# Moving DVE operands of the pair-merging and degree one-hot stages from SBUF to PSUM, and replacing the replicated bf16 iota table with a broadcast fp32 one

A Trainium2 kernel in raw Bass, reviewed for correctness before it was run.

## The reference

~~~python
import numpy as np
import jax
import jax.numpy as jnp
def _softmax(x, axis=-1):
    return jax.nn.softmax(x, axis=axis)
def _gelu(x):
    return jax.nn.gelu(x, approximate=True)
def _silu(x):
    return jax.nn.silu(x)
def _sigmoid(x):
    return jax.nn.sigmoid(x)
def _layernorm(x, axis=-1, eps=1e-05):
    m = jnp.mean(x, axis=axis, keepdims=True)
    v = jnp.var(x, axis=axis, keepdims=True)
    return (x - m) / jnp.sqrt(v + eps)
def _scatter_add(tgt, idx, src, axis=0):
    return tgt.at[idx].add(src)
def _segment_sum(src, seg, n):
    return jax.ops.segment_sum(src, seg, n)
kernel_name = 'mk_gnn_ffn_d1_gnn_r8_dd4e93'
def setup_inputs(seed: int=0):
    np.random.seed(seed)
    _w = jnp.asarray
    def _rec_inputs():
        import jax
        import jax.numpy as jnp
        _gk = jax.random.key(seed)
        x = -0.0003713 + 1 * jax.random.normal(jax.random.fold_in(_gk, 1), (6250, 256), jnp.float32)
        src = jax.random.randint(jax.random.fold_in(_gk, 2), (100000,), 0, 6250, jnp.int32)
        dst = jax.random.randint(jax.random.fold_in(_gk, 3), (100000,), 0, 6250, jnp.int32)
        _o = jnp.argsort(dst, stable=True)
        src = src[_o]
        dst = dst[_o]
        edge_weight = jax.random.uniform(jax.random.fold_in(_gk, 12), (100000,), jnp.float32, 0.0, 0.999999)
        return (x, src, dst, edge_weight)
    x, src, dst, edge_weight = _rec_inputs()
    def _L0_gnn_setup():
        import jax, jax.numpy as jnp
        import numpy as np
        N = 6250
        D = 256
        E = 200000
        BN_EPS = 1e-05
        def gcn_conv(x, src, dst, w, W, b, n):
            xw = x @ W
            deg = jax.ops.segment_sum(w, dst, num_segments=n)
            dinv = jnp.where(deg > 0, jax.lax.rsqrt(deg), 0.0)
            norm = dinv[src] * w * dinv[dst]
            out = jax.ops.segment_sum(xw[src] * norm[:, None], dst, num_segments=n)
            return out + b
        key = jax.random.key(seed)
        ks = jax.random.split(key, 9)
        x = jax.random.normal(ks[0], (N, D), dtype=jnp.float32)
        edge_index = jax.random.randint(ks[1], (2, E), 0, N, dtype=jnp.int64)
        edge_weight = jax.random.uniform(ks[2], (E,), dtype=jnp.float32)
        s = 1.0 / np.sqrt(D)
        W1 = jax.random.uniform(ks[3], (D, D), minval=-s, maxval=s, dtype=jnp.float32)
        b1 = jnp.zeros((D,), dtype=jnp.float32)
        W2 = jax.random.uniform(ks[4], (D, D), minval=-s, maxval=s, dtype=jnp.float32)
        b2 = jnp.zeros((D,), dtype=jnp.float32)
        gamma = jnp.ones((D,), dtype=jnp.float32)
        beta = jnp.zeros((D,), dtype=jnp.float32)
        return {'x': x, 'edge_index': edge_index, 'edge_weight': edge_weight, 'W1': W1, 'b1': b1, 'W2': W2, 'b2': b2, 'gamma': gamma, 'beta': beta}
    _L0_gnn_all = _L0_gnn_setup()
    _L0_gnn_in = {k: v for k, v in _L0_gnn_all.items() if k in ('W1', 'b1', 'W2', 'b2', 'gamma', 'beta')}
    del _L0_gnn_all
    def _L0_ffn_setup():
        import jax, jax.numpy as jnp
        import numpy as np
        B, T, D, H, E = (16, 512, 256, 512, 8)
        key = jax.random.key(seed)
        ks = jax.random.split(key, 5)
        x = jax.random.normal(ks[0], (B, T, D), dtype=jnp.float32)
        gate_w = jax.random.normal(ks[1], (D, E), dtype=jnp.float32) * 0.02
        gate_b = jnp.zeros((E,), dtype=jnp.float32)
        W1 = jax.random.normal(ks[2], (E, D, H), dtype=jnp.float32) * 0.02
        b1 = jnp.zeros((E, H), dtype=jnp.float32)
        W2 = jax.random.normal(ks[3], (E, H, D), dtype=jnp.float32) * 0.02
        b2 = jnp.zeros((E, D), dtype=jnp.float32)
        return {'x': x, 'gate_w': gate_w, 'gate_b': gate_b, 'W1': W1, 'b1': b1, 'W2': W2, 'b2': b2}
    _L0_ffn_all = _L0_ffn_setup()
    _L0_ffn_in = {k: v for k, v in _L0_ffn_all.items() if k in ('gate_w', 'gate_b', 'W1', 'b1', 'W2', 'b2')}
    del _L0_ffn_all
    return {'x': x, 'src': src, 'dst': dst, 'edge_weight': edge_weight, 'L0_gnn_W1': _L0_gnn_in['W1'], 'L0_gnn_b1': _L0_gnn_in['b1'], 'L0_gnn_W2': _L0_gnn_in['W2'], 'L0_gnn_b2': _L0_gnn_in['b2'], 'L0_gnn_gamma': _L0_gnn_in['gamma'], 'L0_gnn_beta': _L0_gnn_in['beta'], 'L0_ffn_gate_w': _L0_ffn_in['gate_w'], 'L0_ffn_gate_b': _L0_ffn_in['gate_b'], 'L0_ffn_W1': _L0_ffn_in['W1'], 'L0_ffn_b1': _L0_ffn_in['b1'], 'L0_ffn_W2': _L0_ffn_in['W2'], 'L0_ffn_b2': _L0_ffn_in['b2']}
def reference(x, src, dst, edge_weight, L0_gnn_W1, L0_gnn_b1, L0_gnn_W2, L0_gnn_b2, L0_gnn_gamma, L0_gnn_beta, L0_ffn_gate_w, L0_ffn_gate_b, L0_ffn_W1, L0_ffn_b1, L0_ffn_W2, L0_ffn_b2):
    import jax
    import jax.numpy as jnp
    def _L0_gnn_ref(x, edge_index, edge_weight, W1, b1, W2, b2, gamma, beta):
        import jax, jax.numpy as jnp
        import numpy as np
        N = 6250
        D = 256
        E = 200000
        BN_EPS = 1e-05
        def gcn_conv(x, src, dst, w, W, b, n):
            xw = x @ W
            deg = jax.ops.segment_sum(w, dst, num_segments=n)
            dinv = jnp.where(deg > 0, jax.lax.rsqrt(deg), 0.0)
            norm = dinv[src] * w * dinv[dst]
            out = jax.ops.segment_sum(xw[src] * norm[:, None], dst, num_segments=n)
            return out + b
        n = x.shape[0]
        loop = jnp.arange(n, dtype=edge_index.dtype)
        src = jnp.concatenate([edge_index[0], loop])
        dst = jnp.concatenate([edge_index[1], loop])
        w = jnp.concatenate([edge_weight, jnp.ones((n,), dtype=edge_weight.dtype)])
        identity = x
        out = gcn_conv(x, src, dst, w, W1, b1, n)
        out = jax.nn.relu(out)
        out = gcn_conv(out, src, dst, w, W2, b2, n)
        mean = out.mean(axis=0)
        var = out.var(axis=0)
        out = (out - mean) * jax.lax.rsqrt(var + BN_EPS) * gamma + beta
        out = out + identity
        return jax.nn.relu(out)
    def _L0_ffn_ref(x, gate_w, gate_b, W1, b1, W2, b2):
        import jax, jax.numpy as jnp
        import numpy as np
        B, T, D, H, E = (16, 512, 256, 512, 8)
        Bb, Tt, Dd = x.shape
        Ee = gate_w.shape[1]
        xf = x.reshape(-1, Dd)
        N = xf.shape[0]
        logits = xf @ gate_w + gate_b
        probs = jax.nn.softmax(logits, axis=-1)
        top2_vals, top2_idx = jax.lax.top_k(probs, 2)
        cw = jnp.zeros((N, Ee), dtype=xf.dtype).at[jnp.arange(N)[:, None], top2_idx].add(top2_vals)
        def step(acc, params):
            w1, bb1, w2, bb2, we = params
            h = jax.nn.gelu(xf @ w1 + bb1, approximate=False)
            y = h @ w2 + bb2
            return (acc + we[:, None] * y, None)
        out, _ = jax.lax.scan(step, jnp.zeros_like(xf), (W1, b1, W2, b2, cw.T))
        return out.reshape(Bb, Tt, Dd)
    edge_index = jnp.stack([src, dst])
    x = x + _L0_gnn_ref(_layernorm(x, axis=-1), edge_index, edge_weight, L0_gnn_W1, L0_gnn_b1, L0_gnn_W2, L0_gnn_b2, L0_gnn_gamma, L0_gnn_beta)
    x = x + _L0_ffn_ref(_layernorm(x, axis=-1)[None], L0_ffn_gate_w, L0_ffn_gate_b, L0_ffn_W1, L0_ffn_b1, L0_ffn_W2, L0_ffn_b2)[0]
    return x
_drawn_inputs = setup_inputs
def setup_inputs(seed=0):
    import zlib
    import numpy as np
    out = dict(_drawn_inputs(seed))
    spreads = {'L0_gnn_b1': (0.0, 0.1),
     'L0_gnn_b2': (0.0, 0.8),
     'L0_gnn_gamma': (1.0, 0.2),
     'L0_gnn_beta': (0.0, 0.1),
     'L0_ffn_gate_b': (0.0, 0.739),
     'L0_ffn_b1': (0.0, 0.8),
     'L0_ffn_b2': (0.0, 0.538)}
    factors = {'L0_ffn_gate_w': 3.429, 'L0_ffn_W1': 4.916, 'L0_ffn_W2': 4.621}
    for name, (base, spread) in spreads.items():
        noise = np.random.default_rng([zlib.crc32(name.encode()), seed]).standard_normal(out[name].shape)
        drawn = base * np.exp(spread * noise) if base else spread * noise
        out[name] = jnp.asarray(drawn.astype(out[name].dtype))
    for name, factor in factors.items():
        out[name] = (out[name] * factor).astype(out[name].dtype)
    return out
~~~

## The kernel before

This version passed the check below.

Parts that the change does not touch are left out, as marked.

~~~python
from contextlib import ExitStack, contextmanager
import concourse.bass as bass
from concourse import mybir
F32 = mybir.dt.float32
I32 = mybir.dt.int32
BF16 = mybir.dt.bfloat16
ALU = mybir.AluOpType
ACT = mybir.ActivationFunctionType
AX_X = mybir.AxisListType.X
P = 128
CH = 7
GT = 14
OH = 8
WIN = 448
DG = 16
BG = 4
RW = 256
HALO = 48
MAXIN = 40
DQ = 7
KEY = 8192
ASLOTS = 7
XSLOTS = 8
XLEAD = 6
SLACK = 80
SCALED = 4
HOTS = 3
LN_EPS = 1e-05
BN_EPS = 1e-05
# ... lines 30 to 44 left out
def gnn_ffn(nc, x, src, dst, edge_weight, g_W1, g_b1, g_W2, g_b2, g_gamma, g_beta,
            gate_w, gate_b, e_W1, e_b1, e_W2, e_b2, out):
    N, D = x.shape
    E = src.shape[0]
    NX, _, H = e_W1.shape
    KC = D // P
    HC = H // P
    NT = -(-N // P)
    TAIL = N - (NT - 1) * P
    NP = NT * P
    NCH = NT // CH
    ET = -(-E // (P * 2 * GT)) * 2 * GT
    NG = ET // GT
    RB = -(-(ET + 2 * GT) // P)
    EC = RB * P
    EFULL = E // P // P
    EROWS = E // P - EFULL * P
    EREST = E - (EFULL * P + EROWS) * P
    NW = NP // WIN
    FT = (2 * N + NX * (P - 1)) // P
    assert NT == NCH * CH and NP == NW * WIN and EFULL == RB - 1 and ET % (2 * OH) == 0 and KC == 2
    NB = DG // BG
    DT = DG * GT
    DR = DT * P // RW
    BW = BG * P
    CELLS = NB * NP * BW
    UNITS = NB * NT
    PACE = GT * P * N // E
    GG = NG - DG
    assert NG % (2 * DQ) == 0 and DQ * GT * P <= 2 * GT * D + 2 * GT * P + ASLOTS * BG * P
    RH = HALO + RW + HALO
    HW = RW // 2
# ... lines 77 to 79 left out
    pairs = nc.dram_tensor("pair_weights", (CELLS + DT * P, 1), F32, kind="Internal").ap()
    y_tab = [nc.dram_tensor(f"conv{n}_rows", (NP, D), F32, kind="Internal").ap() for n in range(2)]
    rows_x = nc.dram_tensor("rows_for_experts", (NP + P, D + 4), F32, kind="Internal").ap()
    with ExitStack() as ctx:
        def sb(name, cols, dt=F32):
            return ctx.enter_context(nc.sbuf_tensor(name, [P, cols], dt))
        def sem(name):
            return ctx.enter_context(nc.semaphore(name))
        X = sb("X", NT * D)
        ACC = sb("ACC", KC * NP)
        arena = sb("arena", NX * (KC * H + HC * D))
        acc = ACC[:, :].rearrange("p (c n) -> p c n", c=KC)
        edge_row = [arena[:, n * EC:(n + 1) * EC] for n in range(8)]
        src_row, dst_row, w_row = edge_row[0].bitcast(I32), edge_row[1].bitcast(I32), edge_row[2]
        src_rowf, dst_rowf = edge_row[3], edge_row[4]
        dst_lo, dst_hi, dint = edge_row[5], edge_row[6], edge_row[7].bitcast(I32)
        at = 2 * GT * D
        G = arena[:, 0:at]
        S = arena[:, at:at + 2 * GT * P]
# ... lines 99 to 106 left out
        rows_at = at + ASLOTS * BW
        src_h, dst_h, w_h, key_h = [arena[:, rows_at + n * RH:rows_at + (n + 1) * RH] for n in range(4)]
        src_h, dst_h = src_h.bitcast(I32), dst_h.bitcast(I32)
        sum_rows = arena[:, rows_at:rows_at + 2 * D]
        assert 2 * D <= 4 * RH
        rows_at += 4 * RH
        cell_at, spare_at = [arena[:, rows_at + n * DT:rows_at + (n + 1) * DT] for n in range(2)]
        assert rows_at + 2 * DT <= NX * (KC * H + HC * D)
        LO = arena[:, at:at + 2 * OH * P]
        at += 2 * OH * P
        HI = arena[:, at:at + 2 * OH * NT]
        w1s = arena[:, 0:4 * KC * H]
        w2e = arena[:, NX * KC * H:NX * (KC * H + HC * D)]
        at = 0
        def early(cols, dt=F32):
            nonlocal at
            n = cols if dt == F32 else cols // 2
            at += n
            return ACC[:, at - n:at].bitcast(dt) if dt != F32 else ACC[:, at - n:at]
        lob = arena[:, 0:DQ * GT * P].bitcast(BF16)
        iota_b = early(GT * P, BF16)
        lo_b, second = early(EC, BF16), early(EC, BF16)
        w_part = [early(EC, BF16) for _ in range(3)]
        w_rest = early(EC)
        w_split = early(6 * ET, BF16)
        w_group = early(2 * DQ * 6 * GT, BF16)
        sums = w_rest[:, 0:6 * (NG + 2 * DQ)]
        deg_cols, deg_rows, tile_is = early(2 * NG), early(P), early(NT)
        tile_col = early(2)
        tile_i = early(NG).bitcast(I32)
        tile_f = early(2 * NG)
        eq8 = early(8 * (HALO + RW), BF16)
        had8 = early(8 * RW, BF16)
        had, had_f = early(RW, BF16), early(RW)
        int_f = early(2 * RH)
        assert at <= KC * NP
        at = 0
# ... lines 144 to 149 left out
        DX = D + 4
        T8 = NT * NX
        XN = late(2 * CH * DX)
        prob, sel1, sel2, sA, sB = [late(T8) for _ in range(5)]
        pos, texp_f, texp_i, tile_past = late(2 * NT), late(FT), late(FT, I32), late(FT)
        choice = late(4 * NT)
        tile_b = late(2 * NT, BF16)
        pos_i = prob[:, 0:2 * NT].bitcast(I32)
        pos_lo, pos_hi = [prob[:, n * NT:(n + 1) * NT].bitcast(BF16) for n in (2, 3)]
        slot_i = prob[:, 4 * NT:4 * NT + FT].bitcast(I32)
        ffn_at = at
        hot_lo = [late(CH * P, BF16) for _ in range(HOTS)]
# ... lines 162 to 173 left out
        assert 2 * CH * D <= 4 * EC
        base_f, base_i = sb("base_f", NG), sb("base_i", NG, I32)
        bad, bad2, flag_i = sb("bad", 4), sb("bad2", 4), sb("flag_i", 4, I32)
        gstg = sb("gstg", 2, I32)
        iota = sb("iota", WIN)
        offs = sb("offs", NW)
        dcol = sb("dcol", NW)
# ... lines 181 to 196 left out
        mean_b, scale_b = sb("mean_b", D), sb("scale_b", D)
        b1rows, sd_b = ln, ln[:, 0:D]
        z_sum, sq_sum = tmp[:, 0:D], tmp[:, D:2 * D]
        shift_b, b2_shifted = scale_b, mean_b
        cell_i, cell_w = mean_b[:, 0:DT].bitcast(I32), scale_b[:, 0:DT]
        red, cw1, cw2 = sb("red", NT), sb("cw1", NT), sb("cw2", NT)
        valid = sb("valid", NT)
        nmean, ssq = valid, red
        cap, capx, endx = sb("cap", NX), sb("capx", NX), sb("endx", NX)
        cap_i = sb("cap_i", NX, I32)
        wab, wcol = sb("wab", 4), sb("wcol", 4)
        dscr = sb("dscr", 1)
        psum = ctx.enter_context(nc.psum_tensor("psum", [P, 8, 512], F32))
        def bank(b, cols, n=1):
            return psum[:, b:b + n, :].rearrange("p b f -> p (b f)")[:, 0:cols]
        ld_edges, ld_const, ld_exp = sem("ld_edges"), sem("ld_const"), sem("ld_exp")
        ld_x = [sem(f"ld_x{n}") for n in range(NCH)]
        pads_set = sem("pads_set")
        spare_zeroed = sem("spare_zeroed")
        consts_set, pool_chain = sem("consts_set"), sem("pool_chain")
        dve_chain, act_chain = sem("dve_chain"), sem("act_chain")
        edge_f, edges_turned = sem("edge_f"), sem("edges_turned")
        dstT_set, base_bc, bad_set, bad_sum, flag_set = [sem(n) for n in ("dstT_set", "base_bc", "bad_set", "bad_sum", "flag_set")]
        b1_turned = sem("b1_turned")
        oh_free, hi_ready, deg_done = sem("oh_free"), sem("hi_ready"), sem("deg_done")
        var_set, sd_set, sc_set = sem("var_set"), sem("sd_set"), sem("sc_set")
        lob_ready, deg_summed, deg_spread, deg_turned = [sem(n) for n in ("lob_ready", "deg_summed", "deg_spread", "deg_turned")]
        moments_set, y_ready, y0_act, y0_dve = [sem(n) for n in ("moments_set", "y_ready", "y0_act", "y0_dve")]
        self_turned, self_added = sem("self_turned"), sem("self_added")
        ld_rows, cells_at = sem("ld_rows"), sem("cells_at")
        pairs_summed, pairs_turned, cells_set = sem("pairs_summed"), sem("pairs_turned"), sem("cells_set")
# ... lines 228 to 261 left out
        LOADS = 9
        ROW_LOADS = 8
        BEFORE = (21, 0)
        assert BEFORE[0] % ASLOTS == 0 and NT % ASLOTS == 0 and (UNITS - BEFORE[0]) % ASLOTS == 0
        SETS = -(-NT // 4)
        PER_GROUP = ((6, 1), (16, 3))
        TURN_LAG = 3
# ... lines 269 to 304 left out
        FINISH = [finish_of(layer) for layer in range(2)]
        SLOT_CH = [(NCH + 1) // 2, NCH // 2]
        FFN_TURNS = (FT - 2) // XSLOTS
        Y_DVE = 4
        SUM_TURN = 2
        def sliding(row, at, n, step, width):
            a = row[:, at:at + 1]
            return bass.AP(a.tensor, a.offset, [a.ap[0], [step, n], [1, width]])
# ... lines 313 to 333 left out
        with nc.Block() as block:
            @block.sync
            def _(sp):
# ... lines 337 to 347 left out
                for a, r in ((src, src_h), (dst, dst_h)):
                    rows = a[0:(DR + 1) * RW].rearrange("(p e) -> p e", e=RW)
                    sp.dma_start(r[0:DR, HALO:HALO + RW], rows[0:DR, :]).then_inc(ld_rows, 16)
                    sp.dma_start(r[0:DR, HALO + RW:RH], rows[1:DR + 1, 0:HALO]).then_inc(ld_rows, 16)
                    sp.dma_start(r[1:DR, 0:HALO], rows[0:DR - 1, RW - HALO:RW]).then_inc(ld_rows, 16)
                rows = edge_weight[0:DR * RW].rearrange("(p e) -> p e", e=RW)
                sp.dma_start(w_h[0:DR, HALO:HALO + RW], rows).then_inc(ld_rows, 16)
                sp.dma_start(w_h[0:DR - 1, HALO + RW:RH], rows[1:DR, 0:HALO]).then_inc(ld_rows, 16)
                def load_x():
                    for c in range(NCH):
# ... lines 358 to 363 left out
                for b in range(NB):
                    if b == 1:
                        load_x()
                    sp.dma_start(pairs[b * NP * BW:(b + 1) * NP * BW, :].rearrange("(p r c) o -> p r (c o)", p=P, c=D),
                                 zeros[:, :].unsqueeze(1).broadcast_to([P, NP * BW // (P * D), D])).then_inc(filled[b], 16)
                sp.dma_start(rows_x[NP:NP + P, 0:D], zeros[:, :]).then_inc(spare_zeroed, 16)
                sp.dma_start(rows_x[NP:NP + P, D:DX], zeros[:, 0:DX - D]).then_inc(spare_zeroed, 16)
# ... lines 371 to 425 left out
                def first_weights(n):
# ... lines 427 to 429 left out
                    sp.dma_start(w1s[:, n % 4 * KC * H:(n % 4 + 1) * KC * H].rearrange("p (c h) -> p c h", c=KC),
                                 e_W1[bass.ds(e, 1), :, :].rearrange("e (c p) h -> p (e c) h", p=P)).then_inc(w1_in[n % 4], 16)
                sp.wait_ge(b1_turned, 2)
                for n in range(3):
# ... lines 434 to 436 left out
                for u in range(4):
                    sp.wait_ge(added_out[u], 16 * len(range(u, FT, 4)))
            @block.gpsimd
            def _(pool):
                chain = Chain(pool, pool_chain)
                g = nc.gpsimd
                g.iota(iota[:, :], [[1, WIN]], base=0, channel_multiplier=0, allow_small_or_imprecise_dtypes=True)
                g.iota(offs[:, :], [[-WIN, NW]], base=0, channel_multiplier=0, allow_small_or_imprecise_dtypes=True)
                g.iota(rank8[:, :], [[-1, NX]], base=NX, channel_multiplier=0, allow_small_or_imprecise_dtypes=True)
                g.iota(place[:, :], [[0, 1]], base=0, channel_multiplier=1, allow_small_or_imprecise_dtypes=True)
                g.iota(spare[:, :], [[0, 1]], base=NP + P, channel_multiplier=1, allow_small_or_imprecise_dtypes=True)
                g.iota(tile_at[:, :], [[P, FT]], base=0, channel_multiplier=0, allow_small_or_imprecise_dtypes=True)
                g.memset(ident[:, :], 0.0)
                g.memset(before[:, :], 0.0)
                g.memset(ones[:, :], 1.0)
                g.iota(iota_b.rearrange("p (n t) -> p n t", t=GT), [[1, P], [0, GT]], base=0, channel_multiplier=0,
                       allow_small_or_imprecise_dtypes=True)
                chain(g.memset(not_pad[:, :], 0.0))
                g.affine_select(out=ident[:, :], in_=ident[:, :], compare_op=ALU.not_equal, fill=1.0, base=0,
                                pattern=[[-1, P]], channel_multiplier=1)
                g.affine_select(out=before[:, :], in_=before[:, :], compare_op=ALU.is_ge, fill=1.0, base=0,
                                pattern=[[-1, P]], channel_multiplier=1)
                g.iota(cell_at.rearrange("p (b k t) -> p b k t", b=NB, t=GT), [[NP * BW // P, NB], [1, BG], [0, GT]], base=0,
                       channel_multiplier=0, allow_small_or_imprecise_dtypes=True)
                g.iota(spare_at, [[P, DT]], base=0, channel_multiplier=1,
                       allow_small_or_imprecise_dtypes=True).then_inc(cells_at, 1)
                g.affine_select(out=not_pad[:, :], in_=not_pad[:, :], compare_op=ALU.is_gt, fill=-1.0, base=TAIL,
                                pattern=[[0, P]], channel_multiplier=-1).then_inc(consts_set, 1)
                def take_turn(sem_turn, n, at=0):
                    pool.wait_ge(sem_turn, n)
                    g.tensor_tensor(turns[:, at:at + 1], zeros[:, 0:1], zeros[:, 1:2], ALU.add).then_inc(sem_turn, 1)
                pool.sem_inc(gen_turn, 1)
# ... lines 469 to 471 left out
                with pool.If(general == 0):
                    for b in range(NB):
                        pool.wait_ge(filled[b], 16)
                        for h in range(2):
                            pool.wait_ge(cells_set, h + 1)
                            for r in range(b * BG * GT // 2, (b + 1) * BG * GT // 2):
                                t = h * DR + r
                                pool.indirect_dma_start(pairs, bass.IndirectOffsetOnAxis(cell_i[:, t:t + 1], 0),
                                                        cell_w[:, t:t + 1], None).then_inc(paired[b], 16)
                pool.wait_ge(src_ready, 1)
                pool.wait_ge(sc_set, 1)
                for layer in range(2):
                    for n in range(2):
                        pool.wait_ge(y_stored[n], 16 * SLOT_CH[n] * (layer + 1))
                    with pool.If(general == 0):
                        for k in range(GG):
# ... lines 488 to 491 left out
                            for j in range(GT):
                                n, t = k % 2 * GT + j, (DG + k) * GT + j
                                pool.indirect_dma_start(
                                    G[:, n * D:(n + 1) * D], None, y_tab[layer],
                                    bass.IndirectOffsetOnAxis(srcT[:, t:t + 1], 0)).then_inc(gathered[n // 2], 16)
                    with pool.Else():
                        with pool.Fori(0, ET) as i:
                            pool.wait_ge(gen_staged, i + (ET * layer + 1))
                            take_turn(gen_turn, i + (ET * layer + 1))
                            pool.indirect_dma_start(
                                G[:, 0:D], None, y_tab[layer],
                                bass.IndirectOffsetOnAxis(gstg[:, 0:1], 0)).then_inc(gen_gathered, 16)
                pool.wait_ge(bn_set, 1)
                for c in range(NCH):
# ... lines 506 to 516 left out
                g.iota(tile_b.rearrange("p (k t) -> p k t", k=2), [[0, 2], [1, NT]], base=1, channel_multiplier=0,
                       allow_small_or_imprecise_dtypes=True).then_inc(iota7_set, 1)
                pool.wait_ge(choice_set, 1)
                for c in range(NCH):
# ... lines 521 to 531 left out
                for c in range(2 * NCH):
# ... lines 533 to 536 left out
                    g.tensor_tensor(node[:, :, 1], at.rearrange("p n t -> p t n"),
                                    tile_b[:, rows].unsqueeze(2).broadcast_to([P, CH, FT]), ALU.mult).then_inc(hot_tile, 1)
                for n in range(2):
                    pool.wait_ge(xn_stored[n], 16 * SLOT_CH[n])
                pool.wait_ge(spare_zeroed, 32)
                pool.wait_ge(total_set, 16 * (NCH + 1))
                def gather(n):
# ... lines 544 to 547 left out
                    pool.indirect_dma_start(xs[:, u * DX:(u + 1) * DX], None, rows_x,
                                            bass.IndirectOffsetOnAxis(slot_i[:, n:n + 1], 0)).then_inc(xs_in[u // 2], 16)
                def scatter_add(n):
                    u = n % 4
# ... lines 552 to 721 left out
            def _(dve):
                chain, gen_chain, chain_fast = [Chain(dve, x) for x in (dve_chain, sem_gen_chain, fast_chain)]
                v = nc.vector
                last0 = EFULL * P
                v.memset(src_row[:, last0:EC], 0).then_inc(pads_set, 1)
                v.memset(dst_row[:, last0:EC], N - 1).then_inc(pads_set, 1)
                v.memset(w_row[:, last0:EC], 0.0).then_inc(pads_set, 1)
                v.memset(X[:, (NT - 1) * D:NT * D], 0.0).then_inc(pads_set, 1)
                v.memset(zeros[:, :], 0.0).then_inc(pads_set, 1)
                v.memset(src_h[:, 0:HALO], -1).then_inc(pads_set, 1)
                v.memset(dst_h[:, 0:HALO], -1).then_inc(pads_set, 1)
                v.memset(w_h[:, HALO + RW:RH], 0.0).then_inc(pads_set, 1)
                v.memset(bad2[:, :], 0.0)
                dve.sem_inc(oh_free, 2)
# ... lines 736 to 739 left out
                dve.wait_ge(edges_turned, 1)
                v.tensor_copy(dstT[:, :], bank(0, EC, 2)).then_inc(dstT_set, 1)
                chain(v.tensor_copy(dint[:, :], bank(0, EC, 2)))
                dve.wait_ge(base_bc, 1)
# ... lines 744 to 752 left out
                dve.wait_ge(ld_rows, 16 * ROW_LOADS)
                seen, first = int_f[0:DR, 0:RH], int_f[0:DR, RH:2 * RH]
                v.tensor_copy(seen, src_h[0:DR, :])
                chain(v.tensor_copy(first, dst_h[0:DR, :]))
                chain(v.scalar_tensor_tensor(out=key_h[0:DR, :], in0=first, scalar=float(KEY), in1=seen,
                                             op0=ALU.mult, op1=ALU.add))
                g_pace = tile_f[:, 0:NG]
                chain(v.scalar_tensor_tensor(out=g_pace, in0=iota[:, 0:NG], scalar=float(-PACE), in1=base_f[:, :],
                                             op0=ALU.mult, op1=ALU.add))
                v.tensor_reduce(bad[:, 1:2], g_pace, AX_X, ALU.max)
# ... lines 763 to 765 left out
                v.tensor_reduce(bad2[0:DR, 0:1], key_h[0:DR, :], AX_X, ALU.max)
                chain(v.tensor_tensor(eqw[0:DR, 0:RW], first[:, HALO:HALO + RW],
                                      first[:, HALO + MAXIN + 1:HALO + MAXIN + 1 + RW], ALU.is_equal))
                chain(v.tensor_reduce(bad2[0:DR, 1:2], eqw[0:DR, 0:RW], AX_X, ALU.max))
                chain(v.tensor_scalar(bad2[0:DR, 2:3], bad2[0:DR, 0:1], float(2 ** 24 - KEY), bad2[0:DR, 1:2],
# ... lines 771 to 774 left out
                v.tensor_copy(flag_i[:, 0:1], bad[:, 0:1]).then_inc(flag_set, 1)
                dve.wait_ge(edges_turned, 2)
                chain(v.tensor_copy(wT[:, :], bank(2, EC, 2)))
                dve.wait_ge(edges_turned, 3)
                v.tensor_copy(srcT[:, :], bank(4, EC, 2)).then_inc(src_ready, 1)
                SPAN = HALO + HW
                same = eq8[0:DR, 0:8 * SPAN].rearrange("p (d i) -> p d i", d=8)
                wsame = eqw[0:DR, 0:8 * HW].rearrange("p (d i) -> p d i", d=8)
                key, wrow = key_h[0:DR, :], w_h[0:DR, :]
                had3 = had8[0:DR, 0:8 * HW].rearrange("p (d i) -> p d i", d=8)
                def by_half(ap, h):
                    return ap.rearrange("p (r h) -> p h r", h=2)[:, h]
                for h in range(2):
                    o = h * HW
                    had_h, wsum_h = had[0:DR, o:o + HW], wsum[0:DR, o:o + HW]
                    for c in range(MAXIN // 8):
                        d0 = 8 * c + 1
                        chain(v.tensor_tensor(same, key[:, o:o + SPAN].unsqueeze(1).broadcast_to([DR, 8, SPAN]),
                                              sliding(key, o + d0, 8, 1, SPAN), ALU.is_equal))
                        v.tensor_tensor(wsame, same[:, :, HALO:SPAN], sliding(wrow, o + HALO + d0, 8, 1, HW), ALU.mult)
                        chain(v.tensor_tensor(had3[:, 0:4], sliding(eq8[0:DR, :], HALO - d0, 4, SPAN - 1, HW),
                                              sliding(eq8[0:DR, :], HALO - d0 + 4 * (SPAN - 1), 4, SPAN - 1, HW), ALU.max))
                        v.tensor_tensor(had3[:, 4:6], had3[:, 0:2], had3[:, 2:4], ALU.max)
                        chain(v.tensor_tensor(wsame[:, 0:4], wsame[:, 0:4], wsame[:, 4:8], ALU.add))
                        v.tensor_tensor(had3[:, 6], had3[:, 4], had3[:, 5], ALU.max)
                        chain(v.tensor_tensor(wsame[:, 0:2], wsame[:, 0:2], wsame[:, 2:4], ALU.add))
                        v.tensor_tensor(had_h, had3[:, 6], had3[:, 6] if c == 0 else had_h, ALU.max)
                        chain(v.tensor_tensor(wsame[:, 0], wsame[:, 0], wsame[:, 1], ALU.add))
                        chain(v.tensor_tensor(wsum_h, wsame[:, 0], wrow[:, HALO + o:HALO + o + HW] if c == 0 else wsum_h,
                                              ALU.add))
                    v.tensor_copy(had_f[0:DR, o:o + HW], had_h).then_inc(pairs_summed, 1)
                    if h == 0:
                        dve.wait_ge(cells_at, 1)
                    cells = slice(h * DR, (h + 1) * DR)
                    chain(v.scalar_tensor_tensor(out=cell[:, cells], in0=by_half(bank(4, EC, 2)[:, 0:DT], h), scalar=float(BW),
                                                 in1=by_half(dst_rel[:, 0:DT], h), op0=ALU.mult, op1=ALU.add))
                    chain(v.scalar_tensor_tensor(out=cell[:, cells], in0=by_half(cell_at, h), scalar=float(P),
                                                 in1=cell[:, cells], op0=ALU.mult, op1=ALU.add))
                    chain(v.scalar_tensor_tensor(out=hop[:, cells], in0=by_half(spare_at, h), scalar=float(CELLS),
                                                 in1=cell[:, cells], op0=ALU.add, op1=ALU.subtract))
                    dve.wait_ge(pairs_turned, h + 1)
                    v.tensor_copy(cell_w[:, cells], bank(h, 2 * DR)[:, DR:2 * DR])
                    chain(v.tensor_tensor(hop[:, cells], hop[:, cells], bank(h, 2 * DR)[:, 0:DR], ALU.mult))
                    chain(v.tensor_tensor(cell[:, cells], cell[:, cells], hop[:, cells], ALU.add))
                    v.tensor_copy(cell_i[:, cells], cell[:, cells]).then_inc(cells_set, 1)
                v.tensor_scalar(dst_lo[:, :].bitcast(I32), dint[:, :], P - 1, None, ALU.bitwise_and)
                v.tensor_scalar(dst_hi[:, :].bitcast(I32), dint[:, :], P.bit_length() - 1, None, ALU.logical_shift_right)
                chain(v.tensor_scalar(tile_i[:, :], base_i[:, :], P.bit_length() - 1, None, ALU.logical_shift_right))
                tiles2 = tile_f[:, :].rearrange("p (g s) -> p g s", s=2)
                v.tensor_copy(tiles2[:, :, 0], tile_i[:, :])
                v.tensor_copy(lo_b, dst_lo[:, :].bitcast(I32))
                chain(v.tensor_copy(dint[:, :].bitcast(F32), dst_hi[:, :].bitcast(I32)))
                v.tensor_scalar(tiles2[:, :, 1], tiles2[:, :, 0], 1.0, None, ALU.add)
                v.tensor_tensor(second[:, 0:ET].rearrange("p (g t) -> p g t", t=GT),
                                dint[:, 0:ET].bitcast(F32).rearrange("p (g t) -> p g t", t=GT),
                                tiles2[:, :, 0:1].broadcast_to([P, NG, GT]), ALU.subtract)
                chain(v.tensor_copy(w_part[0], wT[:, :]))
                chain(v.tensor_tensor(w_rest, wT[:, :], w_part[0], ALU.subtract))
                chain(v.tensor_copy(w_part[1], w_rest))
                chain(v.tensor_tensor(w_rest, w_rest, w_part[1], ALU.subtract))
                chain(v.tensor_copy(w_part[2], w_rest))
                split = w_split.rearrange("p (t s k) -> p t s k", s=2, k=3)
                for k in range(3):
                    v.tensor_tensor(split[:, :, 1, k], w_part[k][:, 0:ET], second[:, 0:ET], ALU.mult)
                chain(v.tensor_copy(dscr[:, :], zeros[:, 0:1]))
                for k in range(3):
                    v.tensor_tensor(split[:, :, 0, k], w_part[k][:, 0:ET], split[:, :, 1, k], ALU.subtract)
                chain(v.tensor_copy(dscr[:, :], zeros[:, 0:1]))
                general = dve.value_load(flag_i[0:1, 0:1], min_val=0, max_val=1)
                dve.wait_ge(consts_set, 1)
                with dve.If(general == 0):
                    with dve.Fori(0, NG // (2 * DQ)) as i:
                        for h in range(2):
                            dve.wait_ge(oh_free, i * 2 + (h + 1))
                            v.tensor_copy(sums[:, bass.ds(i * (12 * DQ) + h * 6 * DQ, 6 * DQ)], bank(2 + h, 6 * DQ))
                            for q in range(h * DQ, (h + 1) * DQ):
                                v.tensor_copy(w_group[:, q * 6 * GT:(q + 1) * 6 * GT],
                                              w_split[:, bass.ds(i * (12 * DQ * GT) + q * 6 * GT, 6 * GT)])
                                v.tensor_tensor(lob[:, q * GT * P:(q + 1) * GT * P].rearrange("p (n t) -> p n t", t=GT),
                                                iota_b.rearrange("p (n t) -> p n t", t=GT),
                                                lo_b[:, bass.ds(i * (2 * DQ * GT) + q * GT, GT)].unsqueeze(1).broadcast_to(
                                                    [P, P, GT]), ALU.is_equal).then_inc(lob_ready, 1)
                    dve.wait_ge(oh_free, 2 + NG // DQ)
                    for h in range(2):
                        ins = v.tensor_copy(sums[:, 6 * (NG + h * DQ):6 * (NG + (h + 1) * DQ)], bank(2 + h, 6 * DQ))
                    chain_fast(ins)
                    v.tensor_reduce(deg_cols, sums[:, 12 * DQ:6 * (NG + 2 * DQ)].rearrange("p (g k) -> p g k", k=3), AX_X,
                                    ALU.add).then_inc(deg_summed, 1)
                    dve.wait_ge(deg_turned, 1)
                    v.tensor_copy(deg_rows[0:2 * NG, :], bank(0, P)[0:2 * NG, :])
                    chain_fast(v.tensor_copy(tile_col[0:2 * NG, 0:1], bank(1, P)[0:2 * NG, 0:1]))
                    v.tensor_scalar(tile_is[0:2 * NG, :], iota[0:2 * NG, 0:NT], tile_col[0:2 * NG, 0:1], None,
                                    ALU.is_equal).then_inc(deg_spread, 1)
                with dve.Else():
                    gen_chain(v.tensor_copy(dst_lo[:, :], dst_lo[:, :].bitcast(I32)))
                    gen_chain(v.tensor_copy(dst_hi[:, :], dint[:, :].bitcast(F32)))
                    with dve.Fori(0, ET // (2 * OH)) as i:
                        for h in range(2):
                            dve.wait_ge(oh_free, i * 2 + (h + 1))
                            for j in range(OH):
                                n = h * OH + j
                                t = i * (2 * OH) + n
                                v.tensor_scalar(LO[:, n * P:(n + 1) * P], iota[:, 0:P], dst_lo[:, bass.ds(t, 1)], None,
                                                ALU.is_equal)
                                v.tensor_scalar(HI[:, n * NT:(n + 1) * NT], iota[:, 0:NT], dst_hi[:, bass.ds(t, 1)],
                                                wT[:, bass.ds(t, 1)], ALU.is_equal, ALU.mult).then_inc(hi_ready, 1)
                dve.wait_ge(b1_turned, 1)
                v.tensor_copy(b1e[:, :], bank(6, NX * HC)[:, 0:NX * HC])
# ... lines 883 to 958 left out
                def aggregate(layer):
# ... lines 960 to 1018 left out
                    with dve.Else():
                        with gen_chain.loop(ET, 1) as i:
                            v.tensor_copy(gstg[:, 0:1], srcT[:, bass.ds(i, 1)]).then_inc(gen_staged, 1)
                            gen_chain(v.tensor_scalar(dcol[:, :], offs[:, :], dstT[:, bass.ds(i, 1)], None, ALU.add))
                            for w in range(NW):
# ... lines 1024 to 1149 left out
                for c in range(2 * NCH):
# ... lines 1151 to 1156 left out
                    v.tensor_tensor(hot_lo[c % HOTS].rearrange("p (n t) -> p n t", t=CH), by_slot,
                                    pos_lo[:, rows].unsqueeze(1).broadcast_to([P, P, CH]), ALU.is_equal).then_inc(hot_ready, 1)
                    if c % HOTS == 0:
                        dve.wait_ge(hot_at, c + 1)
                        v.tensor_tensor(node[:, :, 1], at.rearrange("p n t -> p t n"),
                                        tile_b[:, rows].unsqueeze(2).broadcast_to([P, CH, FT]), ALU.mult).then_inc(hot_ready, 1)
                dve.wait_ge(slots_done, 1)
                node_lo, node_hi = [bank(5, 2 * FT)[:, k * FT:(k + 1) * FT] for k in range(2)]
# ... lines 1165 to 1190 left out
                def ffn_step(j, u):
# ... lines 1192 to 1198 left out
                    v.tensor_tensor(yb[:, (u % 2) * D:(u % 2 + 1) * D], bank(4 + u % 2, D),
                                    b2e[:, bass.ds(e * D, D)], ALU.add).then_inc(yb_ready, 1)
                take_in(0, 0)
                take_in(1, 1)
                by_eights(dve, ffn_step)
            @block.tensor
            def _(pe):
# ... lines 1206 to 1214 left out
                pe.wait_ge(dstT_set, 1)
                m.matmul(bank(6, NG), ones[0:1, :], dstT[0:1, 0:ET:GT], start=True, stop=True).then_inc(base_bc, 1)
                turn_edges(1, w_row)
                pe.wait_ge(edge_f, 2)
                turn_edges(2, src_rowf)
                pe.wait_ge(bad_set, 1)
                m.matmul(bank(6, 1), ones[:, :], bad[:, 3:4], start=True, stop=True).then_inc(bad_sum, 1)
                pe.wait_ge(flag_set, 1)
                general = pe.value_load(flag_i[0:1, 0:1], min_val=0, max_val=1)
# ... lines 1224 to 1231 left out
                with pe.If(general == 0):
                    with pe.Fori(0, NG // (2 * DQ)) as i:
                        for h in range(2):
                            for r in range(DQ):
                                q = h * DQ + r
                                pe.wait_ge(lob_ready, i * (2 * DQ) + (q + 1))
                                hot = lob[:, q * GT * P:(q + 1) * GT * P].rearrange("p (n t) -> p n t", t=GT)
                                for j in range(GT):
# ... lines 1240 to 1247 left out
                    m.matmul(bank(7, NT), deg_rows[0:2 * NG, :], tile_is[0:2 * NG, :], start=True,
                             stop=True).then_inc(deg_done, 1)
                with pe.Else():
                    m.matmul(bank(7, NT), ident[:, :], zeros[:, 0:NT], start=True, stop=False, skip_group_check=True)
# ... lines 1252 to 1259 left out
                    m.matmul(bank(7, NT), ident[:, :], zeros[:, 0:NT], start=False, stop=True,
                             skip_group_check=True).then_inc(deg_done, 1)
                def turn_self(layer, n, t, b):
                    pe.wait_ge(y_ready, n + 1)
# ... lines 1264 to 1281 left out
                def mean_of_first():
                    t = FINISH[1][0][0]
                    pe.wait_ge(lin_used, NT + 1)
                    m.matmul(bank(4 + (NT + 1) % 2, D).rearrange("p (c n) -> p c n", c=KC), ones[:, :],
                             acc[:, :, t * P:(t + 1) * P], start=True, stop=True).then_inc(first_mean, 1)
                def linear_rest(layer, first):
                    for i in range(first, NT):
# ... lines 1289 to 1406 left out
                add_up(acc_sum, ones, by_half(z_sum), first=True)
                add_up(acc_sum, not_pad, acc[:, :, (NT - 1) * P:NT * P], last=True).then_inc(sum_done, 1)
                pe.wait_ge(sq_used, NT)
                add_up(acc_sq, ones, by_half(sq_sum), first=True)
                add_up(acc_sq, not_pad, by_half(ln[:, ((NT - 1) % 2) * D:((NT - 1) % 2 + 1) * D]),
                       last=True).then_inc(sum_done, 1)
                def turn_normed(c, j):
                    q = c * CH + j
# ... lines 1415 to 1425 left out
                for c in range(NCH):
                    lag = 2 if c == NCH - 1 else CH
                    for j in range(CH + lag):
                        if j < CH:
                            turn_normed(c, j)
                        if j >= lag:
                            gate(c * CH + j - lag)
                m.matmul(bank(3, 8), ident[:, :], zeros[:, 0:8], start=True, stop=True).then_inc(logit_done, 1)
                pe.wait_ge(member_set, 1)
                m.matmul(bank(3, T8), before[:, :], prob[:, :], start=True, stop=True)
                m.matmul(bank(4, T8), ones[:, :], prob[:, :], start=True, stop=True).then_inc(rank_done, 1)
                for c in range(2 * NCH):
                    pe.wait_ge(hot_ready, c + 1 + c // HOTS + 1)
# ... lines 1439 to 1445 left out
                    ins.then_inc(hot_used, 1)
                m.matmul(bank(3, 8), ident[:, :], zeros[:, 0:8], start=True, stop=True).then_inc(slots_done, 1)
                pe.wait_ge(b1_turned, 2)
                pe.wait_ge(ld_exp, 16 * NX)
# ... lines 1450 to 1489 left out
_INS = ['x', 'src', 'dst', 'edge_weight', 'L0_gnn_W1', 'L0_gnn_b1', 'L0_gnn_W2', 'L0_gnn_b2', 'L0_gnn_gamma',
        'L0_gnn_beta', 'L0_ffn_gate_w', 'L0_ffn_gate_b', 'L0_ffn_W1', 'L0_ffn_b1', 'L0_ffn_W2', 'L0_ffn_b2']
_OUTS = [((6250, 256), 'float32')]
def kernel(**inputs):
# ... lines 1494 to 1499 left out
    for name in _INS:
        a = _np.ascontiguousarray(inputs[name])
        arrays[f"in_{name}_dram"] = a
        args.append(nc.dram_tensor(f"in_{name}_dram", a.shape, _mybir.dt.from_np(a.dtype), kind="ExternalInput").ap())
    for i, (shape, dtype) in enumerate(_OUTS):
        dt = _mybir.dt.from_np(_np.dtype(dtype))
        args.append(nc.dram_tensor(f"out_{i}_dram", shape, dt, kind="ExternalOutput").ap())
# ... lines 1507 to 1510 left out
~~~

## The change

The second half of the pair-merging pass reads its keys and weights from copies in PSUM banks 7 and 3, so each two-input Vector instruction that reads a copy takes one operand from PSUM and one from SBUF. That avoids the second SBUF read interface shared with GpSimd, which is issuing indirect DMAs at that time. The degree one-hot build likewise reads a broadcast 128-column iota from bank 7 and compares it with fp32 low indices. This removes the replicated bf16 iota table and one GpSimd instruction.

~~~diff
--- before.py
+++ after.py
@@ -123,10 +123,9 @@
             n = cols if dt == F32 else cols // 2
             at += n
             return ACC[:, at - n:at].bitcast(dt) if dt != F32 else ACC[:, at - n:at]
         lob = arena[:, 0:DQ * GT * P].bitcast(BF16)
-        iota_b = early(GT * P, BF16)
-        lo_b, second = early(EC, BF16), early(EC, BF16)
+        lo_f, second = early(EC), early(EC, BF16)
         w_part = [early(EC, BF16) for _ in range(3)]
         w_rest = early(EC)
         w_split = early(6 * ET, BF16)
         w_group = early(2 * DQ * 6 * GT, BF16)
@@ -208,8 +207,9 @@
         dscr = sb("dscr", 1)
         psum = ctx.enter_context(nc.psum_tensor("psum", [P, 8, 512], F32))
         def bank(b, cols, n=1):
             return psum[:, b:b + n, :].rearrange("p b f -> p (b f)")[:, 0:cols]
+        key_p, iota_p, w_p = bank(7, RH), bank(7, RH + P)[:, RH:RH + P], bank(3, RH)
         ld_edges, ld_const, ld_exp = sem("ld_edges"), sem("ld_const"), sem("ld_exp")
         ld_x = [sem(f"ld_x{n}") for n in range(NCH)]
         pads_set = sem("pads_set")
         spare_zeroed = sem("spare_zeroed")
@@ -448,10 +448,8 @@
                 g.iota(tile_at[:, :], [[P, FT]], base=0, channel_multiplier=0, allow_small_or_imprecise_dtypes=True)
                 g.memset(ident[:, :], 0.0)
                 g.memset(before[:, :], 0.0)
                 g.memset(ones[:, :], 1.0)
-                g.iota(iota_b.rearrange("p (n t) -> p n t", t=GT), [[1, P], [0, GT]], base=0, channel_multiplier=0,
-                       allow_small_or_imprecise_dtypes=True)
                 chain(g.memset(not_pad[:, :], 0.0))
                 g.affine_select(out=ident[:, :], in_=ident[:, :], compare_op=ALU.not_equal, fill=1.0, base=0,
                                 pattern=[[-1, P]], channel_multiplier=1)
                 g.affine_select(out=before[:, :], in_=before[:, :], compare_op=ALU.is_ge, fill=1.0, base=0,
@@ -786,13 +784,18 @@
                     return ap.rearrange("p (r h) -> p h r", h=2)[:, h]
                 for h in range(2):
                     o = h * HW
                     had_h, wsum_h = had[0:DR, o:o + HW], wsum[0:DR, o:o + HW]
+                    key0, wrow0 = (key_p[0:DR, :], w_p[0:DR, :]) if h else (key, wrow)
+                    if h:
+                        v.tensor_copy(key0, key)
+                        v.tensor_copy(iota_p, iota[:, 0:P])
+                        chain(v.tensor_copy(wrow0, wrow))
                     for c in range(MAXIN // 8):
                         d0 = 8 * c + 1
-                        chain(v.tensor_tensor(same, key[:, o:o + SPAN].unsqueeze(1).broadcast_to([DR, 8, SPAN]),
+                        chain(v.tensor_tensor(same, key0[:, o:o + SPAN].unsqueeze(1).broadcast_to([DR, 8, SPAN]),
                                               sliding(key, o + d0, 8, 1, SPAN), ALU.is_equal))
-                        v.tensor_tensor(wsame, same[:, :, HALO:SPAN], sliding(wrow, o + HALO + d0, 8, 1, HW), ALU.mult)
+                        v.tensor_tensor(wsame, same[:, :, HALO:SPAN], sliding(wrow0, o + HALO + d0, 8, 1, HW), ALU.mult)
                         chain(v.tensor_tensor(had3[:, 0:4], sliding(eq8[0:DR, :], HALO - d0, 4, SPAN - 1, HW),
                                               sliding(eq8[0:DR, :], HALO - d0 + 4 * (SPAN - 1), 4, SPAN - 1, HW), ALU.max))
                         v.tensor_tensor(had3[:, 4:6], had3[:, 0:2], had3[:, 2:4], ALU.max)
                         chain(v.tensor_tensor(wsame[:, 0:4], wsame[:, 0:4], wsame[:, 4:8], ALU.add))
@@ -821,9 +824,9 @@
                 v.tensor_scalar(dst_hi[:, :].bitcast(I32), dint[:, :], P.bit_length() - 1, None, ALU.logical_shift_right)
                 chain(v.tensor_scalar(tile_i[:, :], base_i[:, :], P.bit_length() - 1, None, ALU.logical_shift_right))
                 tiles2 = tile_f[:, :].rearrange("p (g s) -> p g s", s=2)
                 v.tensor_copy(tiles2[:, :, 0], tile_i[:, :])
-                v.tensor_copy(lo_b, dst_lo[:, :].bitcast(I32))
+                v.tensor_copy(lo_f, dst_lo[:, :].bitcast(I32))
                 chain(v.tensor_copy(dint[:, :].bitcast(F32), dst_hi[:, :].bitcast(I32)))
                 v.tensor_scalar(tiles2[:, :, 1], tiles2[:, :, 0], 1.0, None, ALU.add)
                 v.tensor_tensor(second[:, 0:ET].rearrange("p (g t) -> p g t", t=GT),
                                 dint[:, 0:ET].bitcast(F32).rearrange("p (g t) -> p g t", t=GT),
@@ -850,10 +853,10 @@
                             for q in range(h * DQ, (h + 1) * DQ):
                                 v.tensor_copy(w_group[:, q * 6 * GT:(q + 1) * 6 * GT],
                                               w_split[:, bass.ds(i * (12 * DQ * GT) + q * 6 * GT, 6 * GT)])
                                 v.tensor_tensor(lob[:, q * GT * P:(q + 1) * GT * P].rearrange("p (n t) -> p n t", t=GT),
-                                                iota_b.rearrange("p (n t) -> p n t", t=GT),
-                                                lo_b[:, bass.ds(i * (2 * DQ * GT) + q * GT, GT)].unsqueeze(1).broadcast_to(
+                                                iota_p.unsqueeze(2).broadcast_to([P, P, GT]),
+                                                lo_f[:, bass.ds(i * (2 * DQ * GT) + q * GT, GT)].unsqueeze(1).broadcast_to(
                                                     [P, P, GT]), ALU.is_equal).then_inc(lob_ready, 1)
                     dve.wait_ge(oh_free, 2 + NG // DQ)
                     for h in range(2):
                         ins = v.tensor_copy(sums[:, 6 * (NG + h * DQ):6 * (NG + (h + 1) * DQ)], bank(2 + h, 6 * DQ))
~~~

## The check

The check is the build for the chip, then a run in the instruction-level simulator with its race detector on. The run must end, and the outputs must be finite and agree with the reference within bounds. The ways it can end:

A. it passes
B. a data race: two accesses to the same memory (SBUF, PSUM or DRAM) that nothing orders, a PSUM bank conflict among them
C. a semaphore race: a wait that different increments can meet, or an increment or clear that is not ordered with a wait and can change what the wait sees
D. deadlock or hang: instructions wait on each other for ever, whether the build finds the cycle, the simulator stops, or the run times out
E. NaN or inf turns up in an output or on the way
F. wrong values: finite, but they differ from the reference by more than the check allows
G. a read of memory that was never written or still holds another tile's data, or an access out of bounds
H. the build refuses the kernel: no space, an operand or instruction that the hardware rules do not allow, or a check of the builder such as low-precision accumulation
I. the chip stops the program with an error

## The review, before the run

**Sizes.** `RH` = 48+256+48 = 352, `DR` = 112, `GT` = 14, `EC` = 896. `key_p` takes columns 0–351 of bank 7, `iota_p` 352–479, and `w_p` 0–351 of bank 3. Every operand stays inside one bank.

**Least trusted: initialisation of the copied weight rows.** The new line is `chain(v.tensor_copy(wrow0, wrow))`, with `wrow = w_h[0:DR, :]`, so it reads all 352 columns. The writers of `w_h` are:
- the DMA into `w_h[0:DR, HALO:HALO + RW]`, columns 48–303;
- the DMA into `w_h[0:DR - 1, HALO + RW:RH]`, columns 304–351;
- `v.memset(w_h[:, HALO + RW:RH], 0.0)`, the same right halo.

Nothing shown writes columns 0–47. The left-halo memsets cover only `src_h` and `dst_h`. `ROW_LOADS = 8` equals 3 + 3 + 2, so no third weight DMA exists.

The old code never touched those columns. `sliding(wrow, o + HALO + d0, ...)` starts at column 49 or later, and the seed `wrow[:, HALO + o:...]` starts at 48. `w_h` lies around arena column 15040, above `lob` (0–12543) and the edge rows (0–7167). No earlier owner in the visible code leaves finite data there.

The copy therefore reads 112 × 48 never-written fp32 values, which the simulator holds as NaN, and puts them in bank 3 columns 0–47. On the first degree trip `v.tensor_copy(sums[...], bank(2 + h, 6 * DQ))` with h = 1 reads columns 0–41 of that bank and carries the NaN into `sums[42:84]`.

The reduction into `deg_cols` starts at `12 * DQ` = 84 and the PE later overwrites the bank, so the NaN would not reach the output arithmetically. A check of the instruction's operands or results would still stop at the copy. `w_h[0:DR, HALO:RH]` into `w_p[0:DR, HALO:RH]` would have sufficed. `key_h` is safe, because `src_h` and `dst_h` have both halos filled.

**PSUM sharing.** Bank 3 held transposed weights, and `chain(v.tensor_copy(wT[:, :], bank(2, EC, 2)))` finishes before the overwrite. The PE's first degree matmul into bank 3 follows `lob_ready`, after all `w_p` reads. Bank 7 is written by the PE only after `deg_spread`, which follows every `iota_p` read. In the general branch, the PE's bank 7 write should follow `pairs_summed`, though the PE's wait is in omitted lines. The pair transposes go to banks 0 and 1.

**DVE ordering.** The chain on the `wrow0` copy also covers the two copies before it. The chained `dint` copy covers `lo_f`. `iota` was already read for `g_pace`; the PE transposes behind `edges_turned` need `ident`, which should place that read after the GpSimd constants.

**Operand rules.** Each new instruction has at most one PSUM tensor input, as the Trainium skill's "PSUM — Partial Sum Buffer" page requires. All PSUM writes are fp32. `sliding` over `w_p` ends by column 343, inside the bank.

**Early layout in ACC.** Removing `iota_b` (896 columns) and growing `lo_b` (448) to `lo_f` (896) shifts later items down 448 columns. The total falls from 10759 to 10311, under 12544. All these buffers are dead before aggregation writes `acc`.

**Numerics.** Low indices 0–127 are exact in fp32, and the is_equal output is 0 or 1 in bf16. Keys are copied fp32 to fp32. Degree and pair values are unchanged.

**Counts.** `lob_ready`, `oh_free`, `pairs_summed`, `cells_set` and `consts_set` keep their increments and waits.

The remaining doubt is how the fault is reported: as a read of unwritten memory, as a NaN on the way, or not at all because the values are discarded.

A 0.13, B 0.04, C 0.01, D 0.01, E 0.36, F 0.02, G 0.41, H 0.02, I 0.00

Forecast: G.

## The result

The version read memory that it had not written, or went out of bounds.

~~~text
RuntimeError: Attempt to read data for sbuf tensor arena (id: 8) accessed memory that's partially uninitialized
~~~

## The repair

A later version passed the same check. Against the failing version:

~~~diff
--- before.py
+++ after.py
@@ -783,19 +783,19 @@
                 def by_half(ap, h):
                     return ap.rearrange("p (r h) -> p h r", h=2)[:, h]
                 for h in range(2):
                     o = h * HW
                     had_h, wsum_h = had[0:DR, o:o + HW], wsum[0:DR, o:o + HW]
                     key0, wrow0 = (key_p[0:DR, :], w_p[0:DR, :]) if h else (key, wrow)
                     if h:
                         v.tensor_copy(key0, key)
                         v.tensor_copy(iota_p, iota[:, 0:P])
-                        chain(v.tensor_copy(wrow0, wrow))
+                        chain(v.tensor_copy(wrow0[:, HALO:RH], wrow[:, HALO:RH]))
                     for c in range(MAXIN // 8):
                         d0 = 8 * c + 1
                         chain(v.tensor_tensor(same, key0[:, o:o + SPAN].unsqueeze(1).broadcast_to([DR, 8, SPAN]),
                                               sliding(key, o + d0, 8, 1, SPAN), ALU.is_equal))
                         v.tensor_tensor(wsame, same[:, :, HALO:SPAN], sliding(wrow0, o + HALO + d0, 8, 1, HW), ALU.mult)
                         chain(v.tensor_tensor(had3[:, 0:4], sliding(eq8[0:DR, :], HALO - d0, 4, SPAN - 1, HW),
                                               sliding(eq8[0:DR, :], HALO - d0 + 4 * (SPAN - 1), 4, SPAN - 1, HW), ALU.max))
                         v.tensor_tensor(had3[:, 4:6], had3[:, 0:2], had3[:, 2:4], ALU.max)
                         chain(v.tensor_tensor(wsame[:, 0:4], wsame[:, 0:4], wsame[:, 4:8], ALU.add))
~~~

## Why

The failing line is `chain(v.tensor_copy(wrow0, wrow))`, which runs when `h` is 1. Its source is `wrow = w_h[0:DR, :]`, so it reads all `RH` = 48 + 256 + 48 = 352 columns on 112 partitions.

Three printed lines write `w_h`:
- The DMA into `w_h[0:DR, HALO:HALO + RW]` fills columns 48 to 303.
- The DMA into `w_h[0:DR - 1, HALO + RW:RH]` fills columns 304 to 351 of every row but the last.
- `v.memset(w_h[:, HALO + RW:RH], 0.0)` fills the same right halo on every partition, the last row included.

Nothing printed writes columns 0 to 47. The left-halo memsets name only `src_h` and `dst_h`. The left-halo DMA is inside `for a, r in ((src, src_h), (dst, dst_h)):`, so it never reaches the weights. `ROW_LOADS = 8` agrees: three loads each for two index rows and two for the weights.

The gap was harmless before the change. In the code printed, the weights were read only through `sliding(wrow, o + HALO + d0, 8, 1, HW)` and `wrow[:, HALO + o:HALO + o + HW]`. With `o` = 0 and `d0` = 1 these start at columns 49 and 48. Duplicates are searched forward for weights, so the left halo has no use.

The whole-row copy is the first instruction shown to touch columns 0 to 47. Its source range is part written (304 columns) and part not (48 columns). That fits the message, which names `arena`, the tensor that holds `w_h`, and says "partially uninitialized".

The repair has one changed line: `chain(v.tensor_copy(wrow0[:, HALO:RH], wrow[:, HALO:RH]))`. The source is now columns 48 to 351, all written. The later version passed, so this line decides the cause.

It is a cure and not only a way to silence the check, because the dropped columns have no reader through `w_p`. In the second half `o` = `HW` = 128, so the reads of `wrow0` run from column 128 + 48 + 1 = 177 to 128 + 48 + 33 + 7 + 127 = 343. The seed `wrow[:, HALO + o:HALO + o + HW]` still reads SBUF.

Bank 3 keeps older contents in its columns 0 to 47. `wT` was copied out of `bank(2, EC, 2)`, so the transposed weights had filled 896 − 512 = 384 columns of that bank. The first degree trip copies 42 of those columns into `sums`, and these are now initialised values.

The rest of the change needed no repair. `v.tensor_copy(key0, key)` also copies a whole row, but `key_h` is computed from `src_h` and `dst_h`, whose two halos are both filled. The broadcast `iota_p`, the fp32 `lo_f` and the removal of `iota_b` are the same in the version that passed.

A memset of `w_h[:, 0:HALO]` should remove the read of unwritten bytes as well, at the cost of one more instruction; not run. The message gives no instruction or column, so the exact location rests on the one-line repair and the list of writers.

## On a chip

By the code printed, the stray bytes should not reach the output. On a chip the copy would move leftover SBUF bytes into bank 3, the first degree trip would carry columns 0 to 41 into `sums[42:84]`, and the reduction starts at `12 * DQ` = 84, so those copies are never summed. This rests on the printed code alone: the degree matmuls that later write bank 3 are in lines left out, and no chip run is shown.

## The review in hindsight

The review named the line, the columns and the letter. The deciding step was to compare the range the new copy reads with the list of writers: "Nothing shown writes columns 0–47." It then supported this from two sides, with the load count of 8 and with the old reads, which started at column 48 or later.

It also traced where the bytes would go. They pass through bank 3 into `sums[42:84]`, below the first reduced column 84. It expected a check of operands or results to stop at the copy itself, which fits the tool message and the one-line repair. The narrower copy it proposed, `w_h[0:DR, HALO:RH]` into `w_p[0:DR, HALO:RH]`, is the repair that passed.

It left 0.36 on E, as it could not tell how the simulator would name the fault. No real flaw stands out in the reasoning.

## What to carry to other kernels

When a change stages a buffer through a copy, compare the copied range with the union of everything that writes the source, column by column. Earlier readers may have avoided a part that was never filled, and a whole-row copy reads that part for the first time. Sibling buffers of one shape can differ in which margins are initialised, so check each one; here the key rows had both halos and the weight rows only one. Copying just the range that later instructions use avoids reading a margin that nothing needs, and that range still has to be checked against the writers.
